# A change to a kernel

A Trainium2 kernel in Tile. Each change is traced through the code before it is run; then its result is given, and at the end why.

## The inputs

From the reference program:

~~~python
kernel_name = 'mk_decoder_preln_d1_seqx_r8_d90bc3'
~~~

The reference program's inputs, by name, type and shape:

~~~text
x: float32 [64, 64, 128]
ctx_1024: float32 [64, 64, 128]
L0_attn_W_DQ: float32 [128, 32]
L0_attn_b_DQ: float32 [32]
L0_attn_W_UQ: float32 [32, 1024]
L0_attn_b_UQ: float32 [1024]
L0_attn_W_DKV: float32 [128, 32]
L0_attn_b_DKV: float32 [32]
L0_attn_W_UK: float32 [32, 1024]
L0_attn_b_UK: float32 [1024]
L0_attn_W_UV: float32 [32, 1024]
L0_attn_b_UV: float32 [1024]
L0_attn_W_QR: float32 [32, 256]
L0_attn_b_QR: float32 [256]
L0_attn_W_KR: float32 [128, 32]
L0_attn_b_KR: float32 [32]
L0_attn_W_O: float32 [1024, 128]
L0_attn_b_O: float32 [128]
L0_xattn_Wg: float32 [128, 8]
L0_xattn_bg: float32 [8]
L0_xattn_W1: float32 [8, 128, 512]
L0_xattn_b1: float32 [8, 512]
L0_xattn_W2: float32 [8, 512, 128]
L0_xattn_b2: float32 [8, 128]
L0_ffn_gate_w: float32 [32, 128]
L0_ffn_gate_bias: float32 [32]
L0_ffn_w_gate: float32 [32, 64, 128]
L0_ffn_w_up: float32 [32, 64, 128]
L0_ffn_w_down: float32 [32, 128, 64]
L0_ffn_sh_gate: float32 [128, 128]
L0_ffn_sh_up: float32 [128, 128]
L0_ffn_sh_down: float32 [128, 128]
~~~

## The kernel

This version passes the check below. Parts that the changes do not touch are left out, as marked.

~~~python
import math
from contextlib import ExitStack
import concourse.bass as bass
import concourse.tile as tile
from concourse import mybir
from concourse.masks import make_identity
from concourse._compat import with_exitstack
F32 = mybir.dt.float32
F32R = mybir.dt.float32r
BF16 = mybir.dt.bfloat16
I32 = mybir.dt.int32
U32 = mybir.dt.uint32
DRAM = bass.MemoryType.DRAM
AF = mybir.ActivationFunctionType
ALU = mybir.AluOpType
AX = mybir.AxisListType
PSUM = bass.MemoryType.PSUM
P = 128
D = 128
B, S = 64, 64
TOK = B * S
TB = 512
NBLK = TOK // TB
NB = TB // S
NT = TB // P
NTT = TOK // P
H = 8
NQ = H // 2
DC = 32
DK = DC + 1
KA = DC + 2 * DK
HG = 3
NG = (H + HG - 1) // HG
EX = 8
TOPK = 2
XT = 512
XC = XT // P
NX = (TOPK * TOK + EX * (XT - 1)) // XT
FC = 4
ER = 32
NCH = ER // 2
GR = 8
EPS = 1e-5
NEVER = -3.0e38
@with_exitstack
def decoder_kernel(ctx: ExitStack, tc: tile.TileContext, a: dict, out: bass.AP):
    nc = tc.nc
    wp = ctx.enter_context(tc.tile_pool(name="weights", bufs=1))
    sm = ctx.enter_context(tc.tile_pool(name="small", bufs=1))
    dram = ctx.enter_context(tc.tile_pool(name="dram", bufs=1, space=DRAM))
    def load(pool, name, shape, src=None, eng=None):
        t = pool.tile(shape, F32, tag=name, name=name)
        (eng or nc.sync).dma_start(out=t, in_=a[name] if src is None else src)
        return t
    def in_tiles(ap, blk):
        return ap[blk * TB : (blk + 1) * TB, :].rearrange("(n p) d -> p n d", p=P)
    xs = wp.tile([P, NTT, D], F32, tag="xs", name="xs")
    def xblk(blk):
        return xs[:, blk * NT : (blk + 1) * NT, :]
    nc.sync.dma_start(out=xblk(0), in_=in_tiles(a["x"], 0))
    ident = wp.tile([P, P], F32, tag="ident", name="ident")
    make_identity(nc, ident)
    neg_half = wp.tile([P, NT], F32, tag="neg_half", name="neg_half")
    nc.gpsimd.memset(neg_half, -0.5)
    def per_row(ap, shape):
        return ap.unsqueeze(ap.ndim).to_broadcast(shape)
    def pair(pool, name, shape):
        return [pool.tile(shape, F32R, tag=name + x, name=name + x) for x in "hl"]
    def split(hi, lo, src, hi_eng=None, lo_eng=None):
        if hi_eng is nc.vector:
            nc.vector.tensor_copy(hi, src)
        else:
            nc.scalar.copy(hi, src)
        (lo_eng or nc.vector).tensor_tensor(lo, src, hi, ALU.subtract)
    def mm3(out, w, x, start, stop):
        nc.tensor.matmul(out, lhsT=w[0], rhs=x[0], start=start, stop=False)
        nc.tensor.matmul(out, lhsT=w[0], rhs=x[1], start=False, stop=False)
        nc.tensor.matmul(out, lhsT=w[1], rhs=x[0], start=False, stop=stop)
    def moments(x):
        nt = x.shape[1]
        stats = sm.tile([P, NT, 6], F32, tag="stats", name="stats", bufs=2)
        mv = sm.tile([P, NT, 2], F32, tag="mv", name="mv", bufs=3)
        for n in range(nt):
            nc.vector.bn_stats(stats[:, n, :], x[:, n, :])
            nc.vector.bn_aggr(mv[:, n, :], stats[:, n, :])
        ve = sm.tile([P, NT], F32, tag="ve", name="ve", bufs=2)
        nc.vector.tensor_scalar(ve[:, 0:nt], mv[:, 0:nt, 1], EPS, None, ALU.add)
        rstd = sm.tile([P, NT], F32, tag="rstd", name="rstd", bufs=3)
        nc.gpsimd.tensor_tensor(rstd[:, 0:nt], ve[:, 0:nt], neg_half[:, 0:nt], ALU.pow)
        return mv, rstd
    def scaled(x, mv, rstd, pool, tag, bufs):
        xn = pool.tile([P, x.shape[1], D], F32, tag=tag, name=tag, bufs=bufs)
        for n in range(x.shape[1]):
            nc.vector.tensor_scalar(xn[:, n, :], x[:, n, :], mv[:, n, 0:1], rstd[:, n : n + 1], ALU.subtract, ALU.mult)
        return xn
    def scaled_act(x, mv, rstd, pool, tag, bufs):
        n = x.shape[1]
        off = sm.tile([P, NT], F32, tag="off", name="off", bufs=2)
        nc.vector.scalar_tensor_tensor(off[:, 0:n], mv[:, 0:n, 0], -1.0, rstd[:, 0:n], ALU.mult, ALU.mult)
        xn = pool.tile([P, n, D], F32, tag=tag, name=tag, bufs=bufs)
        for i in range(n):
            nc.scalar.activation(
                xn[:, i, :], x[:, i, :], AF.Identity, bias=off[:, i : i + 1], scale=rstd[:, i : i + 1]
            )
        return xn
    def transposed(src, ps, tag, cols=NT):
        pt = ps.tile([D, cols * P], F32, tag=tag, name="pt")
        for n in range(cols):
            nc.tensor.transpose(pt[:, n * P : (n + 1) * P], src[:, n, :], ident)
        return pt
    def transposed_back(yT, ps, tag, cols=NT):
        pt = ps.tile([P, cols, D], F32, tag=tag, name="pt")
        for n in range(cols):
            nc.tensor.transpose(pt[:, n, :], yT[:, n * P : (n + 1) * P], ident)
        return pt
    def drain(g):
        for _ in g:
            pass
    def together(main, n_main, side, n_side):
        done = 0
        for i, _ in enumerate(main):
            while side is not None and done < (i + 1) * n_side / n_main:
                if next(side, "end") == "end":
                    side = None
                done += 1
        if side is not None:
            drain(side)
    slots = dram.tile([NX * XT, D], F32, tag="slots", name="slots")
    results = dram.tile([NX * XT, D], F32, tag="results", name="results")
    slot = [wp.tile([P, NTT], U32, tag=f"slot{k}", name=f"slot{k}") for k in range(TOPK)]
    weight = [wp.tile([P, NTT], F32, tag=f"weight{k}", name=f"weight{k}") for k in range(TOPK)]
    expert = wp.tile([P, NX], I32, tag="expert", name="expert")
    tri = wp.tile([P, EX * EX], F32, tag="tri", name="tri")
    ctx_a = ExitStack()
    wa = ctx_a.enter_context(tc.tile_pool(name="attn_w", bufs=1))
    aa = ctx_a.enter_context(tc.tile_pool(name="attn_a", bufs=2))
    ps = ctx_a.enter_context(tc.tile_pool(name="ps_attn", bufs=1, space=PSUM))
    rt = ctx_a.enter_context(tc.tile_pool(name="route", bufs=1))
    ctx_p = ExitStack()
    prep = ctx_p.enter_context(tc.tile_pool(name="prep", bufs=1))
    w_qk = load(prep, "w_qk", [P, H * (KA + DC + 1)])
    nc.sync.dma_start(out=xblk(1), in_=in_tiles(a["x"], 1))
    w_in = load(wa, "w_in", [P, KA + P + 2])
    w_cq, w_z = w_in[:, 0:KA], w_in[:, KA : KA + P]
    b_cq, b_z = (w_in[:, KA + P + i : KA + P + i + 1] for i in range(2))
    w_uq = w_qk[:, 0 : H * KA].rearrange("p (h c) -> p h c", c=KA)
    w_uk = w_qk[:, H * KA : H * (KA + DC)].rearrange("p (h c) -> p h c", c=DC)
    b_uk = w_qk[:, H * (KA + DC) :]
    m = prep.tile([P, H, KA], F32, tag="m_f", name="m_f")
    for r in (DC, 3 * DC):
        nc.sync.dma_start(out=m[r : r + DC], in_=a["w_qr"])
    own = load(prep, "own", [HG * DK, HG])
    w_vo = prep.tile([P, H * (S + D + 1)], F32, tag="w_vo", name="w_vo")
    w_uv = w_vo[:, 0 : H * (S + 1)].rearrange("p (h c) -> p h c", c=S + 1)
    w_o = w_vo[:, H * (S + 1) :].rearrange("p (h c) -> p h c", c=D)
    b_o = prep.tile([S + 1, D], F32, tag="b_o", name="b_o")
    nc.sync.dma_start(out=b_o[S : S + 1], in_=a["b_o"])
    wg = load(rt, "wg", [D, EX])
    bg = load(rt, "bg", [EX, 1])
    m_hl = pair(wa, "m", [P, H, DK])
    ms_hl = pair(prep, "ms", [P, H, KA])
    vo = wa.tile([S + 1, NQ, D], F32, tag="vo", name="vo")
    b_k = wa.tile([HG * DK, NG], F32, tag="b_k", name="b_k")
    bs_k = prep.tile([KA, H], F32, tag="bs_k", name="bs_k")
    CTX = 4
    def context(blk):
        t = rt.tile([D, TB], F32, tag="ctx", name="ctx", bufs=CTX)
        nc.sync.dma_start(out=t, in_=a["ctxT"][:, blk * TB : (blk + 1) * TB])
        return t
    ctxs = {b: context(b) for b in range(CTX)}
    nc.sync.dma_start(out=w_vo, in_=a["w_vo"])
    def groups():
        return [(g, HG * g, min(HG, H - HG * g)) for g in range(NG)]
    UB = 2
    units = [[0], [1]] + [[b, b + 1] for b in range(2, NBLK, UB)]
    kz2 = [wa.tile([KA, H, UB * NB, S], F32R, tag="kz0", name="kz0")]
    cq2 = [wa.tile([KA, UB * NB, 2, S], F32R, tag=f"cq{k}", name=f"cq{k}") for k in range(2)]
    zb2 = [wa.tile([P, UB * NB, 2, DC], F32, tag=f"zb{k}", name=f"zb{k}") for k in range(2)]
    az3 = [wa.tile([S + 1, NQ, P], F32, tag=f"az{k}", name=f"az{k}") for k in range(3)]
    def blank(k, eng):
        eng.memset(cq2[k].bitcast(F32)[:, :, 1, :], 0.0)
        eng.memset(zb2[k], 0.0)
    def place(blk):
        return (0 if blk < 2 else blk // UB % 2), blk % UB * NB
    def seqs(blk):
        return slice(place(blk)[1], place(blk)[1] + NB)
    SL = 5
    FILL = 4
    agenda = {}
    def plan(at, fn, *args):
        agenda.setdefault(at, []).append((fn, args))
    def prepare_scores():
        for i in range(2):
            hs = slice(i * H // 2, (i + 1) * H // 2)
            pm = ps.tile([DC, H // 2, KA], F32, tag="a", name="pm", bufs=2)
            for h in range(H // 2):
                g = i * H // 2 + h
                nc.tensor.matmul(pm[:, h, :], lhsT=w_uk[:, g, :], rhs=w_uq[:, g, :], start=True, stop=True)
            nc.vector.tensor_copy(m[0:DC, hs], pm)
            nc.scalar.copy(m[2 * DC : 3 * DC, hs], pm)
    def prepare_bias(half):
        if half == 0:
            held["b"] = ps.tile([KA, H], F32, tag="e", name="pbs")
        pb = held["b"]
        for h in range(half * H // 2, (half + 1) * H // 2):
            nc.tensor.matmul(pb[:, h : h + 1], lhsT=w_uq[:, h, :], rhs=b_uk[:, h : h + 1], start=True, stop=True)
        if half == 1:
            nc.vector.tensor_copy(bs_k, held.pop("b"))
    def prepare_packed():
        once = slice(DC, DC + DK)
        for t, ts in zip(m_hl, ms_hl):
            nc.vector.tensor_copy(t, ts[:, :, once])
        w1q = prep.tile([P, H, DK], F32, tag="w1q", name="w1q")
        nc.vector.tensor_copy(w1q, w_uq[:, :, once])
        pb = ps.tile([HG * DK, NG, HG], F32, tag="e", name="pb")
# ... lines 216 to 220 left out
        for g, h, n in groups():
            t = prep.tile([HG * DK, HG], F32, tag="b_own", name="b_own", bufs=NG)
            nc.vector.tensor_tensor(t[0 : n * DK, 0:n], pb[0 : n * DK, g, 0:n], own[0 : n * DK, 0:n], ALU.mult)
            nc.vector.tensor_reduce(b_k[0 : n * DK, g : g + 1], t[0 : n * DK, 0:n], AX.X, ALU.add)
    def prepare_values(q):
        pv = ps.tile([S + 1, D], F32, tag="e", name="pvo")
        for j in range(2):
            h = 2 * q + j
            nc.tensor.matmul(pv, lhsT=w_uv[:, h, :], rhs=w_o[:, h, :], start=j == 0, stop=j == 1)
        nc.scalar.copy(vo[:, q, :], pv)
        if q == 0:
            r = slice(S, S + 1)
            nc.vector.tensor_tensor(vo[r, 0, :], vo[r, 0, :], b_o[r], ALU.add)
    lns, xTs, zs, held, done = {}, {}, {}, {}, {('k', 0)}
    def ln_moments(blk, part):
        if part == 0:
            lns[blk] = [
                sm.tile(s, F32, tag=n, name=n, bufs=3)
# ... lines 239 to 244 left out
        elif part == 2:
            for n in range(NT):
                nc.vector.bn_aggr(mv[:, n, :], stats[:, n, :])
            nc.vector.tensor_scalar(rstd, mv[:, :, 1], EPS, None, ALU.add)
            nc.gpsimd.tensor_tensor(rstd, rstd, neg_half, ALU.pow)
        else:
            nc.vector.scalar_tensor_tensor(off, mv[:, :, 0], -1.0, rstd, ALU.mult, ALU.mult)
    def ln_scale(blk, part):
        if part == 0:
            held["xn", blk] = aa.tile([P, NT, D], F32, tag="xn", name="xn", bufs=2)
        _, _, rstd, off = lns[blk]
        for n in range(2 * part, 2 * part + 2):
            nc.scalar.activation(
                held["xn", blk][:, n, :], xblk(blk)[:, n, :], AF.Identity, bias=off[:, n : n + 1],
                scale=rstd[:, n : n + 1],
            )
    def x_turned(blk, part):
        if part == 0:
            held["x", blk] = transposed_in(held.pop(("xn", blk)))
        elif part == 1:
            xTs[blk] = aa.tile([D, TB], F32, tag="xT", name="xT", bufs=2)
            nc.scalar.copy(xTs[blk], held.pop(("x", blk)))
    def x_turned_copy(blk, part):
        if part == 1:
            x_turned(blk, part)
    def transposed_in(xn):
        pt = ps.tile([D, TB], F32, tag="a", name="pt", bufs=2)
        for n in range(NT):
            nc.tensor.transpose(pt[:, n * P : (n + 1) * P], xn[:, n, :], ident)
        return pt
    def queries(blk, part):
        cq = cq2[place(blk)[0]][:, seqs(blk), 0, :]
        if part == 0:
            pq = held["q", blk] = ps.tile([KA, NB, S], F32, tag="a", name="pq", bufs=2)
            nc.tensor.matmul(pq.rearrange("p b t -> p (b t)"), lhsT=w_cq, rhs=xTs[blk], start=True, stop=True)
        elif part == 1:
            nc.scalar.activation(cq, held["q", blk], AF.Identity, bias=b_cq[0:KA])
        else:
            pq = held.pop(("q", blk))
            done.add(('q', blk))
            nc.vector.scalar_tensor_tensor(cq[0:DC], pq[0:DC], b_cq[0:DC], cq[0:DC], ALU.add, ALU.subtract)
    def z_unit(blk):
        return blk // UB if blk > 1 else -blk
    def latents(blk, part):
        unit = z_unit(blk)
        if part == 0:
            if unit not in zs:
                zs[unit] = aa.tile([P, UB, TB], F32R, tag="z", name="z", bufs=2)
            pz = held["z", blk] = ps.tile([P, TB], F32, tag="a", name="pz", bufs=2)
            nc.tensor.matmul(pz, lhsT=w_z, rhs=xTs[blk], start=True, stop=True)
        z = zs[unit][:, blk % UB]
        if part == 1:
            nc.scalar.activation(z, held["z", blk], AF.Identity, bias=b_z)
        elif part == 2:
            pz = held.pop(("z", blk))
            nc.vector.scalar_tensor_tensor(z[S:P], pz[S:P], b_z[S:P], z[S:P], ALU.add, ALU.subtract)
    def head_keys(h, part):
        kz = kz2[0][:, h, seqs(0), :]
        if part == 0:
            pk = held["k", h] = ps.tile([KA, NB, S], F32, tag="bcbu"[h % 4], name="pks", bufs=2 - h % 2)
# ... lines 305 to 307 left out
        elif part == 1:
            nc.scalar.activation(kz, held["k", h], AF.Identity, bias=bs_k[:, h : h + 1])
        else:
            pk = held.pop(("k", h))
            r = slice(2 * DC, KA - 1)
            nc.vector.scalar_tensor_tensor(kz[r], pk[r], bs_k[r, h : h + 1], kz[r], ALU.add, ALU.subtract)
    def group_keys(u, g, i, part):
        h0, hn = HG * g, min(HG, H - HG * g)
        unit, rows, b = units[u], hn * DK, b_k[0 : hn * DK, g : g + 1]
        if part == 0:
            if i == 0:
                held["kk", u, g] = [
                    aa.tile([HG * DK, UB, TB], F32R, tag=f"kk{x}", name=f"kk{x}", bufs=2) for x in "hl"
                ]
            pk = held["pk", u, g, i] = ps.tile([HG * DK, TB], F32, tag="a", name="pk", bufs=2)
# ... lines 323 to 326 left out
        elif part == 1:
            nc.scalar.activation(
                held["kk", u, g][0][0:rows, i], held["pk", u, g, i][0:rows], AF.Identity, bias=b
            )
        else:
            pk, kk = held.pop(("pk", u, g, i)), held["kk", u, g]
            nc.vector.scalar_tensor_tensor(kk[1][0:rows, i], pk[0:rows], b, kk[0][0:rows, i], ALU.add, ALU.subtract)
            if i == len(unit) - 1:
                n, kz = len(unit), kz2[place(unit[0])[0]]
                all_seqs = slice(seqs(unit[0]).start, seqs(unit[-1]).stop)
                d = [dram.tile([HG * DK, UB * TB], F32, tag=f"kd{x}", name=f"kd{x}", bufs=3) for x in "hl"]
                for x, t in zip(d, kk):
                    nc.sync.dma_start(
                        out=x[0:rows, 0 : n * TB], in_=t[0:rows, 0:n].rearrange("c i t -> c (i t)").bitcast(F32)
                    )
                for r0, width, x in ((0, DC, d[0]), (DC, DK, d[0]), (DC + DK, DK, d[1])):
                    nc.sync.dma_start(
                        out=kz[r0 : r0 + width, h0 : h0 + hn, all_seqs, :].rearrange("c h b t -> c h (b t)").bitcast(F32),
                        in_=x[0:rows, 0 : n * TB].rearrange("(h c) t -> c h t", c=DK)[0:width],
                    )
                held.pop(("kk", u, g))
                if g == NG - 1:
                    done.update(('k', b) for b in unit)
    def block_values(blk, part):
        k, s0 = place(blk)
        if part == 0:
            pv = held["v", blk] = ps.tile([P, NT, DC], F32, tag="e", name="pv")
# ... lines 354 to 356 left out
        else:
            o = part - 1
            for j in range(2):
                nc.scalar.copy(
                    zb2[k][j * S : (j + 1) * S, s0 + o : s0 + NB : 2, j, :], held["v", blk][o * S : (o + 1) * S]
                )
            if o:
                held.pop(("v", blk))
                done.add(('v', blk))
    scale = 1.0 / math.sqrt(D + DC)
    prs, ats, atTs, pus, pos, pts = {}, {}, {}, {}, {}, {}
    def tile_place(t):
        k, s0 = place(t // NT)
        return k, s0 + t % NT * 2
    def scores(t):
        k, s0 = tile_place(t)
        assert {('q', t // NT), ('k', t // NT)} <= done, (t, done)
        prs[t] = ps.tile([P, H, S], F32, tag="b", name="pr", bufs=2)
        for i in range(2):
            nc.tensor.matmul(
                prs[t], lhsT=cq2[k].rearrange("p b k t -> p (b k t)")[:, (2 * s0 + i) * S : (2 * s0 + i + 2) * S],
                rhs=kz2[k][:, :, s0 + i, :], start=i == 0, stop=i == 1,
            )
    mxs, dens = {}, {}
    def largest(t):
        mxs[t] = sm.tile([P, H], F32, tag="amx", name="amx", bufs=2)
        nc.vector.tensor_reduce(mxs[t], prs[t], AX.X, ALU.max)
    def relative(t):
        shape = [P, H, S]
        ats[t] = aa.tile(shape, F32, tag="at", name="at", bufs=4)
        nc.vector.tensor_tensor(ats[t], prs.pop(t), per_row(mxs.pop(t), shape), ALU.subtract)
    def exponent(t):
        nc.scalar.activation(ats[t], ats[t], AF.Exp, scale=scale)
    def total(t):
        dens[t] = sm.tile([P, H], F32, tag="aden", name="aden", bufs=2)
        nc.vector.tensor_reduce(dens[t], ats[t], AX.X, ALU.add)
    def divided(t):
        nc.vector.reciprocal(dens[t], dens[t])
        nc.gpsimd.tensor_tensor(ats[t], ats[t], per_row(dens.pop(t), [P, H, S]), ALU.mult)
    def turned(t):
        pts[t] = ps.tile([P, NQ, P], F32, tag="c", name="pt_at")
        at = ats.pop(t)
        for _ in range(FILL):
            nc.tensor.matmul(pts[t].rearrange("p q t -> p (q t)"), lhsT=idle[:, 0:P], rhs=idle, start=True, stop=True)
        for q in range(NQ):
            nc.tensor.transpose(pts[t][:, q, :], at[:, 2 * q : 2 * q + 2, :].rearrange("p h t -> p (h t)"), ident)
    def turned_copy(t):
        atTs[t] = aa.tile([P, NQ, P], F32, tag="atT", name="atT")
        nc.scalar.copy(atTs[t], pts.pop(t))
    def values(t):
        k, s0 = tile_place(t)
        assert ('v', t // NT) in done, t
        pu = pus[t] = ps.tile([S, NQ, P], F32, tag="u", name="pu")
        atT = atTs.pop(t)
        for i in range(2):
            r = slice(i * S, (i + 1) * S)
            nc.tensor.matmul(
                pu[:, :, r], lhsT=zb2[k][:, s0 + i].rearrange("p j c -> p (j c)"), rhs=atT[:, :, r],
                start=True, stop=True,
            )
    def values_copy(t):
        nc.scalar.copy(az3[t % 3][0:S], pus.pop(t))
    def added(t):
        az = az3[t % 3]
        pos[t] = ps.tile([P, D], F32, tag="d", name="po")
        for q in range(NQ):
            nc.tensor.matmul(pos[t], lhsT=az[:, q, :], rhs=vo[:, q, :], start=q == 0, stop=q == NQ - 1)
    def summed(t):
        nc.vector.tensor_tensor(xs[:, t, :], pos.pop(t), xs[:, t, :], ALU.add)
    two, rows, todo, sent = {}, {}, [], []
    def two_group(t):
        return (t, 1) if t >= NTT - NT else (t // NT * NT, NT)
    def two_stats(t):
        g, n = two_group(t)
        if g == t:
            two[g] = [
                sm.tile(s, F32, tag=k, name=k, bufs=4)
                for k, s in (("t_mv", [P, NT, 2]), ("t_rstd", [P, NT]), ("t_off", [P, NT]))
            ]
            rows[g] = aa.tile([P, n, D], F32, tag=f"xo{n}", name="xo", bufs=4)
        stats = sm.tile([P, 6], F32, tag="t_stats", name="t_stats", bufs=2)
        nc.vector.bn_stats(stats, xs[:, t, :])
        nc.vector.bn_aggr(two[g][0][:, t - g, :], stats)
    def two_scale(g, n, part):
        mv, rstd, off = two[g]
        if part == 0:
            nc.vector.tensor_scalar(rstd[:, 0:n], mv[:, 0:n, 1], EPS, None, ALU.add)
            nc.gpsimd.tensor_tensor(rstd[:, 0:n], rstd[:, 0:n], neg_half[:, 0:n], ALU.pow)
        elif part == 1:
            nc.vector.scalar_tensor_tensor(off[:, 0:n], mv[:, 0:n, 0], -1.0, rstd[:, 0:n], ALU.mult, ALU.mult)
        else:
            i = part - 2
            nc.scalar.activation(
                rows[g][:, i, :], xs[:, g + i, :], AF.Identity, bias=off[:, i : i + 1], scale=rstd[:, i : i + 1]
            )
            todo.append((g, i))
    def send(g, i):
        for k in range(TOPK):
            d = nc.gpsimd.indirect_dma_start(
                out=slots[:, :], out_offset=bass.IndirectOffsetOnAxis(ap=slot[k][:, g + i : g + i + 1], axis=0),
                in_=rows[g][:, i, :], in_offset=None,
            )
            for j in sent:
                tc.declare_no_dep(d.ins, j.ins, reason="every slot is written once")
            sent.append(d)
    shape8 = [P, NTT, EX]
    def rt_tile(name, shape, dtype=F32):
        return rt.tile(shape, dtype, tag=name, name=name)
    lg, top, idx = rt_tile("lg", shape8), rt_tile("top8", shape8), rt_tile("idx8", shape8, U32)
    count, ones_b, tri_b = rt_tile("count", [P, 32]), rt_tile("ones_b", [P, P], BF16), rt_tile("tri_b", [P, P], BF16)
    zero = rt_tile("zero", [P, D])
    def routing_constants():
        nc.gpsimd.memset(ones_b, 1.0)
        nc.gpsimd.memset(tri_b, 1.0)
        nc.gpsimd.affine_select(
            out=tri_b, in_=tri_b, compare_op=ALU.is_gt, fill=0.0, base=0, pattern=[[1, P]], channel_multiplier=-1
        )
        nc.gpsimd.iota(count, [[1, 32]], channel_multiplier=0, allow_small_or_imprecise_dtypes=True)
        nc.gpsimd.memset(zero, 0.0)
    lgT = rt_tile("lgT", [EX, TOK // 2])
    def logits(blk, part):
        if part == 0:
            pl = held["l", blk] = ps.tile([EX, TB], F32, tag="d", name="pl")
            nc.tensor.matmul(pl, lhsT=wg, rhs=ctxs.pop(blk), start=True, stop=True)
            if blk + CTX < NBLK:
                ctxs[blk + CTX] = context(blk + CTX)
        elif part == 1:
            at = blk % 4 * TB
            nc.scalar.activation(lgT[:, at : at + TB], held.pop(("l", blk)), AF.Identity, bias=bg)
    def logits_turned(half):
        pl = ps.tile([P, NTT // 2, EX], F32, tag="e", name="plT")
        for n in range(NTT // 2):
            nc.tensor.transpose(pl[:, n, :], lgT[:, n * P : (n + 1) * P], ident[0:EX, 0:EX])
        nc.vector.tensor_copy(lg[:, half * NTT // 2 : (half + 1) * NTT // 2], pl)
    def best(blk):
        for n in range(blk * NT, (blk + 1) * NT):
            nc.vector.max(top[:, n, :], lg[:, n, :])
        for n in range(blk * NT, (blk + 1) * NT):
            nc.vector.max_index(idx[:, n, :], top[:, n, :], lg[:, n, :])
    def routing():
        ex = rt_tile("ex", [P, NTT])
        nc.vector.tensor_tensor(ex, top[:, :, 1], top[:, :, 0], ALU.subtract)
        best2 = rt_tile("best2", [P, TOPK, NTT])
        for k in range(TOPK):
            nc.vector.tensor_copy(best2[:, k, :], idx[:, :, k])
        yield
        nc.scalar.activation(ex, ex, AF.Exp)
        one = [rt_tile(f"one{k}", shape8) for k in range(TOPK)]
        numbers = count[:, 0:EX].unsqueeze(1).to_broadcast(shape8)
        for k in range(TOPK):
            nc.vector.tensor_tensor(one[k], numbers, per_row(best2[:, k, :], shape8), ALU.is_equal)
        mask = rt_tile("mask", shape8, BF16)
        nc.vector.tensor_tensor(mask, one[0], one[1], ALU.add)
        yield
        pp = ps.tile(shape8, F32, tag="e", name="pp")
# ... lines 512 to 514 left out
        )
        for s in range(1, NTT):
            nc.tensor.matmul(
                pp[:, s:].rearrange("p n e -> p (n e)"), lhsT=ones_b,
                rhs=mask[:, 0 : NTT - s].rearrange("p n e -> p (n e)"), start=False, stop=s == NTT - 1,
            )
        mine = rt_tile("mine", [P, EX])
        nc.vector.tensor_reduce(mine, mask.rearrange("p n e -> p e n"), AX.X, ALU.add)
        mine_b = rt_tile("mine_b", [P, EX], BF16)
        nc.vector.tensor_copy(mine_b, mine)
        pos = rt_tile("pos", shape8)
        nc.vector.tensor_copy(pos, pp)
        yield
        pn = ps.tile([P, EX], F32, tag="e", name="pn")
        nc.tensor.matmul(pn, lhsT=ones_b, rhs=mine_b, start=True, stop=True)
        square = [P, EX, EX]
        full = rt_tile("full", [P, EX])
        nc.vector.tensor_scalar(full, count[:, 0:EX], float(XT), None, ALU.mult)
        nc.vector.tensor_scalar(weight[0], ex, 1.0, None, ALU.add)
        nc.vector.reciprocal(weight[0], weight[0])
        nc.vector.tensor_tensor(weight[1], ex, weight[0], ALU.mult)
        yield
        tiles = rt_tile("tiles", [P, EX])
        nc.vector.tensor_copy(tiles, pn)
        t8 = rt_tile("t8", square)
        nc.vector.tensor_tensor(t8, per_row(tiles, square), full.unsqueeze(1).to_broadcast(square), ALU.is_gt)
        nc.vector.tensor_reduce(tiles, t8, AX.X, ALU.add)
        base = rt_tile("base", [P, EX])
        nc.vector.tensor_tensor(
            t8, tri.rearrange("p (e j) -> p e j", j=EX), tiles.unsqueeze(1).to_broadcast(square), ALU.mult
        )
        nc.vector.tensor_reduce(base, t8, AX.X, ALU.add)
# ... lines 547 to 551 left out
        for k in range(TOPK):
# ... lines 553 to 555 left out
            yield
        past = rt_tile("past", [P, NX, EX])
        nc.vector.tensor_tensor(
            past, per_row(count[:, 0:NX], [P, NX, EX]), tiles.unsqueeze(1).to_broadcast([P, NX, EX]), ALU.is_ge
        )
        ef = rt_tile("ef", [P, NX])
        nc.vector.tensor_reduce(ef, past, AX.X, ALU.add)
        nc.vector.tensor_scalar(expert, ef, float(EX - 1), None, ALU.min)
        yield
    def blank_slots(i):
        nc.sync.dma_start(
            out=slots[i * XT : (i + 1) * XT, :].rearrange("(p r) d -> p r d", p=P),
            in_=zero.unsqueeze(1).to_broadcast([P, XC, D]),
        )
    MANUAL = {mybir.EngineType.PE, mybir.EngineType.DVE, mybir.EngineType.Activation}
    manual = tc.manual_schedule(engines=MANUAL)
    manual.__enter__()
    idle = wp.tile([P, TB], BF16, tag="idle", name="idle")
    nc.vector.memset(idle, 0.0)
    def warm_up(n):
        warm = ps.tile([P, TB], F32, tag="u", name="warm")
        for i in range(n):
            nc.tensor.matmul(warm, lhsT=idle[:, 0:P], rhs=idle, start=True, stop=True)
    warm_up(12)
    tiny = sm.tile([P, 1], F32, tag="tiny", name="tiny")
# ... lines 581 to 584 left out
    whole = wa.tile([P, DC], F32R, tag="whole", name="whole")
    nc.gpsimd.tensor_tensor(whole, ident[:, 0:DC], ident[:, S : S + DC], ALU.add)
    blank(1, nc.gpsimd)
    for k in range(3):
        nc.gpsimd.memset(az3[k][S : S + 1], 1.0)
    routing_constants()
    ln_moments(0, 3)
    for i in range(2):
        ln_scale(0, i)
    for i in range(3):
        ln_moments(1, i)
    prepare_scores()
    prepare_bias(0)
    x_turned(0, 0)
    prepare_bias(1)
    x_turned(0, 1)
    latents(0, 0)
    ln_moments(1, 3)
    split(*ms_hl, m, hi_eng=nc.vector)
    ln_scale(1, 0)
    ln_scale(1, 1)
    latents(0, 1)
    queries(0, 0)
    latents(0, 2)
    x_turned(1, 0)
    queries(0, 1)
    queries(0, 2)
    jobs = [(head_keys, h) for h in range(H)]
    jobs[4:4] = [(x_turned_copy, 1)]
    jobs[7:7] = [(latents, 1)]
    for i in range(len(jobs) + 2):
        for part in (2, 1, 0):
            if 0 <= i - part < len(jobs):
                fn, x = jobs[i - part]
                fn(x, part)
    scores(0)
    for i in range(3):
        block_values(0, i)
    prepare_packed()
    nc.sync.dma_start(out=tri, in_=a["tri"].partition_broadcast(P))
    nc.sync.dma_start(out=xs[:, 2 * NT : 4 * NT, :], in_=a["x"][2 * TB : 4 * TB, :].rearrange("(n p) d -> p n d", p=P))
    def job(at, fn, *args):
        plan(at, fn, *args, 0)
        plan(at + 1, fn, *args, 1)
        plan(at + 3, fn, *args, 2)
    def plan_ln(at, blk):
        for i in range(4):
            plan(at + (0, 1, 2, 4)[i], ln_moments, blk, i)
        for i in range(2):
            plan(at + 6 + i, ln_scale, blk, i)
    def plan_values(at, blk):
        for i in range(3):
            plan(at + i, block_values, blk, i)
    def plan_unit(u, at):
        unit = units[u]
        for g in range(NG):
            for i in range(len(unit)):
                job(at, group_keys, u, g, i)
                at += STEP
        for b in unit:
            job(at, queries, b)
            plan_values(at + 1, b)
            at += STEP
        return at
    def plan_start(at, unit):
        for i, b in enumerate(unit):
            plan_ln(at - 9 + 4 * i, b)
        for fn in (x_turned, latents):
            for b in unit:
                job(at, fn, b)
                at += STEP
        return at
    STEP = 2
    at = max(plan_unit(1, 0), 8)
    for i, b in enumerate(units[2]):
        plan_ln(2 * i, b)
    plan(at - 2, lambda: nc.sync.dma_start(out=xs[:, 4 * NT :, :], in_=a["x"][4 * TB :, :].rearrange("(n p) d -> p n d", p=P)))
    for fn in (x_turned, latents):
        for b in units[2]:
            job(at, fn, b)
            at += STEP
    for u in range(2, len(units)):
        at = max(at + 1, units[u - 1][0] * NT * SL + 1 if u > 2 else 0)
        at = plan_unit(u, at)
        if u + 1 < len(units):
            at = max(at + 2, units[u - 1][0] * NT * SL + 20)
            at = plan_start(at, units[u + 1])
    for q in range(NQ):
        plan((1, 3, 5, 11)[q], prepare_values, q)
    for b in range(NBLK):
        job(b + 1 + b // 4, logits, b)
    plan(6, logits_turned, 0)
    def route():
        logits_turned(1)
        yield
        for b in range(NBLK):
            best(b)
            yield
        yield from routing()
    for i in range(NX):
        plan(2 + i // 2, blank_slots, i)
    routes = route()
    routed = False
    def each(fn, t):
        if 0 <= t < NTT:
            fn(t)
    def now(at):
        nonlocal routed
        for fn, args in agenda.pop(at, ()):
            fn(*args)
        if not routed and at >= ROUTE and not any(k[0] == "v" for k in held):
            routed = next(routes, "end") == "end"
    ROUTE = 12
    SENDS = 2
    t = 0
    while t < NTT + 5 or agenda:
        assert not agenda or min(agenda) >= SL * t, min(agenda)
        if t == 3:
            ctx_p.close()
            stg = ctx_a.enter_context(tc.tile_pool(name="staged", bufs=1))
            kz2.append(stg.tile([KA, H, UB * NB, S], F32R, tag="kz1", name="kz1"))
        each(values, t - 3)
        each(scores, t + 1)
        each(largest, t)
        now(SL * t)
        each(values_copy, t - 3)
        each(relative, t)
        each(turned, t - 2)
        now(SL * t + 1)
        each(exponent, t)
        each(turned_copy, t - 2)
        each(summed, t - 5)
        each(total, t - 1)
        now(SL * t + 2)
# ... lines 719 to 721 left out
        now(SL * t + 3)
        if 0 <= t - 5 < NTT:
            g, n = two_group(t - 5)
            if t - 5 == g + n - 1:
                for i, at in enumerate((4, 7, *range(8, 8 + n))):
                    plan(SL * t + at, two_scale, g, n, i)
        now(SL * t + 4)
        if routed:
            for _ in range(SENDS):
                if todo:
                    send(*todo.pop(0))
        t += 1
    manual.__exit__(None, None, None)
# ... lines 735 to 737 left out
    wf = ctx.enter_context(tc.tile_pool(name="ffn_w", bufs=1))
# ... lines 739 to 743 left out
    xa = ctx_x.enter_context(tc.tile_pool(name="expert_a", bufs=2))
    ps = ctx_x.enter_context(tc.tile_pool(name="ps_expert", bufs=2, space=PSUM))
    def ffn_weights():
        def one(pr, at, src):
            st = xa.tile([P, 512], F32, tag="st", name="st")
            if src.ndim == 2:
                v = st[:, 0 : src.shape[-1]]
            else:
                v = st[:, 0 : src.shape[-1] * src.shape[-2]].rearrange("p (c d) -> p c d", d=src.shape[-1])
            nc.sync.dma_start(out=v, in_=src)
            split(at(pr[0]), at(pr[1]), v)
        one(gate_w, lambda t: t, a["gate_w"])
        yield
        for k in [NCH, *range(0, NCH, 4)]:
            s = slice(k, k + (1 if k == NCH else 4))
            for pr, n in ((f_gate, "f_gate"), (f_up, "f_up"), (f_down, "f_down")):
                one(pr, lambda t: t[:, s, :], a[n][:, s, :])
                yield
    def fetch(i):
        e = nc.sync.value_load(expert[0:1, i : i + 1], min_val=0, max_val=EX - 1)
        st = xa.tile([P, 2, FC * P], F32, tag="ws", name="ws")
        nc.sync.dma_start(out=st[:, 0, :], in_=a["w1"][bass.ds(e, 1)].rearrange("o p f -> (o p) f"))
# ... lines 766 to 769 left out
        w = xa.tile([P, 2, 2, FC * P], F32R, tag="w", name="w", bufs=3)
        split(w[:, 0], w[:, 1], st, hi_eng=nc.vector, lo_eng=nc.gpsimd)
        b = xa.tile([P, FC + 1], F32, tag="b", name="b", bufs=3)
        nc.sync.dma_start(out=b, in_=a["b12"][bass.ds(e, 1)].rearrange("o p k -> (o p) k"))
        x = xa.tile([P, XC, D], F32, tag="x", name="x", bufs=3)
        nc.sync.dma_start(out=x, in_=slots[i * XT : (i + 1) * XT, :].rearrange("(p c) d -> p c d", c=XC))
        return w, b, x
    def expert_tiles():
        fetched = {i: fetch(i) for i in range(2)}
        xTs = {}
        def turn(i):
            pt = transposed(fetched[i][2], ps, "t", XC)
            xTs[i] = [xa.tile([D, XT], F32R, tag=f"xT{k}", name=f"xT{k}") for k in "hl"]
            split(*xTs[i], pt)
        turn(0)
        hs, pys = {}, {}
        def finish(i):
            yT = xa.tile([D, XT], F32, tag="yT", name="yT")
            nc.scalar.activation(yT, pys.pop(i), AF.Identity, bias=fetched[i][1][:, FC : FC + 1])
            return yT
        def store(i, yT):
            pt = transposed_back(yT, ps, "t", XC)
            y = xa.tile([P, XC, D], F32, tag="y", name="y")
            nc.scalar.copy(y, pt)
            nc.sync.dma_start(out=results[i * XT : (i + 1) * XT, :].rearrange("(p c) d -> p c d", c=XC), in_=y)
        def up(i, f):
            w, b, _ = fetched[i]
            ph = ps.tile([P, XT], F32, tag="ph", name="ph", bufs=3)
            s = slice(f * P, (f + 1) * P)
            mm3(ph, (w[:, 0, 0, s], w[:, 1, 0, s]), xTs[i], True, True)
            h = xa.tile([P, XT], F32, tag="h", name="h", bufs=3)
            nc.scalar.activation(h, ph, AF.Relu, bias=b[:, f : f + 1])
            hs[i, f] = [xa.tile([P, XT], F32R, tag=f"h{k}", name=f"h{k}", bufs=4) for k in "hl"]
            split(*hs[i, f], h, hi_eng=nc.vector if f % 2 else None)
        def down(i, f):
            if f == 0:
                pys[i] = ps.tile([D, XT], F32, tag="py", name="py")
            w = fetched[i][0]
            s = slice(f * P, (f + 1) * P)
            mm3(pys[i], (w[:, 0, 1, s], w[:, 1, 1, s]), hs.pop((i, f)), f == 0, f == FC - 1)
        steps = [(i, f) for i in range(NX) for f in range(FC)]
        lag = 2
        y = {}
        for k in range(len(steps) + lag + 3):
# ... lines 814 to 825 left out
            if k - lag - 2 >= 0 and (k - lag - 2) % FC == FC - 1 and (k - lag - 2) // FC < NX:
                i = (k - lag - 2) // FC
                store(i, y.pop(i))
                fetched.pop(i)
            yield
    together(expert_tiles(), NX * FC, ffn_weights(), 18)
    ctx_x.close()
    fa = ctx.enter_context(tc.tile_pool(name="ffn_a", bufs=2))
    ps = ctx.enter_context(tc.tile_pool(name="ps_ffn", bufs=1, space=PSUM))
    gathered = {}
    def gather(blk, n, k):
        if n == 0 and k == 0:
            gathered[blk] = [fa.tile([P, NT, D], F32, tag=f"g{k}", name=f"g{k}") for k in range(TOPK)]
        t = blk * NT + n
        nc.gpsimd.indirect_dma_start(
            out=gathered[blk][k][:, n, :], out_offset=None, in_=results[:, :],
            in_offset=bass.IndirectOffsetOnAxis(ap=slot[k][:, t : t + 1], axis=0),
        )
    CH = NCH + 1
    def chunk(q):
        blk, k = divmod(q, CH)
        return blk, (k if blk == NBLK - 1 else (k - 1) % CH)
    xTs, pts, cds, cs, pgu, gus, hs, accs = {}, {}, {}, {}, {}, {}, {}, {}
    def routed_weights(xT):
        shape = [P, NT, ER]
        def tiny(name, shape):
            return sm.tile(shape, F32, tag=name, name=name)
        pl = ps.tile(shape, F32, tag="t", name="pl")
        for n in range(NT):
            mm3(pl[:, n, :], [t[:, n * P : (n + 1) * P] for t in xT], gate_w, True, True)
        yield
        yield
        scores = tiny("scores", shape)
        nc.scalar.activation(scores, pl, AF.Sigmoid)
        yield
        sc = tiny("sc", shape)
# ... lines 862 to 868 left out
        yield
        best = tiny("best", [P, NT, GR])
        nc.vector.tensor_reduce(best.rearrange("p n g -> p (n g)"), pairs, AX.X, ALU.max)
        yield
        top4 = tiny("top4", [P, NT, GR])
        for n in range(NT):
            nc.vector.max(top4[:, n, :], best[:, n, :])
        yield
        nc.vector.memset(top4[:, :, 4:GR], NEVER)
        yield
        chosen = tiny("chosen", [P, NT, GR])
        for n in range(NT):
            nc.vector.match_replace(chosen[:, n, :], top4[:, n, :], best[:, n, :], NEVER)
        yield
        nc.vector.tensor_tensor(chosen, chosen, best, ALU.not_equal)
        yield
        masked = tiny("masked", shape)
# ... lines 886 to 915 left out
        pt = ps.tile([ER, TB], F32, tag="t", name="pt")
        for n in range(NT):
            nc.tensor.transpose(pt[:, n * P : (n + 1) * P], c[:, n, :], ident)
        yield
        cT = fa.tile([ER, TB], F32, tag="c32T", name="c32T")
        nc.scalar.copy(cT, pt)
        d = dram.tile([ER, TB], F32, tag="c32d", name="c32d", bufs=2)
        nc.sync.dma_start(out=d, in_=cT)
        yield d
    def warm_up(n):
        t = ps.tile([P, TB], F32, tag="ps", name="warm", bufs=6)
        for _ in range(n):
            nc.tensor.matmul(t, lhsT=idle[:, 0:P], rhs=idle, start=True, stop=True)
    WARM = (5, 5, 5, 2)
    def normal(blk, n):
# ... lines 931 to 937 left out
        stats = sm.tile([P, 6], F32, tag="fstats", name="fstats", bufs=2)
        nc.vector.bn_stats(stats, x)
        yield
        mv = sm.tile([P, 2], F32, tag="fmv", name="fmv", bufs=3)
        nc.vector.bn_aggr(mv, stats)
        yield
        rstd = sm.tile([P, 1], F32, tag="frstd", name="frstd", bufs=3)
        nc.vector.tensor_scalar(rstd, mv[:, 1:2], EPS, None, ALU.add)
        nc.gpsimd.tensor_tensor(rstd, rstd, neg_half[:, 0:1], ALU.pow)
        for _ in range(Y[0]):
            yield
        off = sm.tile([P, 1], F32, tag="foff", name="foff", bufs=2)
# ... lines 950 to 952 left out
        xn = fa.tile([P, D], F32, tag="xn", name="xn")
        nc.scalar.activation(xn, x, AF.Identity, bias=off, scale=rstd)
        for _ in range(Y[2]):
            yield
        if n == 0:
            xTs[blk] = [fa.tile([D, TB], F32R, tag=f"xT{k}", name=f"xT{k}", bufs=3) for k in "hl"]
            pts[blk] = ps.tile([D, TB], F32, tag="t", name="pt")
        s = slice(n * P, (n + 1) * P)
        pt = pts[blk][:, s]
        nc.tensor.transpose(pt, xn, ident)
        if blk == 0:
            warm_up(WARM[n])
# ... lines 965 to 971 left out
    APART = 3
    Y = (2, 2, 2, 2, 2)
    PARTS = 5 + sum(Y) + (NT - 1) * APART
    def start(blk):
        tiles = []
        for i in range(PARTS):
            if i % APART == 0 and i // APART < NT:
                tiles.append(normal(blk, i // APART))
            for g in list(tiles):
                if next(g, "end") == "end":
                    tiles.remove(g)
            yield
        for cds[blk] in routed_weights(xTs[blk]):
            yield
    def up(q):
        blk, k = chunk(q)
        pgu[q] = [ps.tile([P, TB], F32, tag="ps", name=n, bufs=6) for n in ("pg", "pu")]
        for p, w in zip(pgu[q], (f_gate, f_up)):
            mm3(p, (w[0][:, k, :], w[1][:, k, :]), xTs[blk], True, True)
    def gate(q):
        gus[q] = fa.tile([P, TB], F32, tag="g", name="g", bufs=GB)
        nc.scalar.activation(gus[q], pgu[q][0], AF.Silu)
    def gated(q):
        nc.vector.tensor_tensor(gus[q], gus[q], pgu.pop(q)[1], ALU.mult)
    def combine(blk, i):
        cs[blk, i] = fa.tile([P, 2, TB], F32, tag="c", name="c", bufs=3)
        rows = cds[blk].rearrange("(k j) t -> j k t", j=2)
        for j in range(2):
            nc.sync.dma_start(
                out=cs[blk, i][j * 64 : (j + 1) * 64], in_=rows[j, 2 * i : 2 * i + 2, :].partition_broadcast(64)
            )
    def weighted(q):
        blk, k = chunk(q)
        if k < NCH:
            nc.gpsimd.tensor_tensor(gus[q], gus[q], cs[blk, k // 2][:, k % 2, :], ALU.mult)
    def high(q):
        hs[q] = [fa.tile([P, TB], F32R, tag=f"h{i}", name=f"h{i}", bufs=8) for i in "hl"]
        nc.scalar.copy(hs[q][0], gus[q])
    def low(q):
        nc.vector.tensor_tensor(hs[q][1], gus.pop(q), hs[q][0], ALU.subtract)
    def down(q):
        blk, k = chunk(q)
        if q % CH == 0:
            accs[blk] = ps.tile([D, TB], F32, tag="acc", name="acc")
        mm3(accs[blk], (f_down[0][:, k, :], f_down[1][:, k, :]), hs.pop(q), q % CH == 0, q % CH == CH - 1)
    def end(blk):
        yT = fa.tile([D, TB], F32, tag="yT", name="yT", bufs=1)
        acc = accs.pop(blk)
        x, to = xblk(blk), in_tiles(out, blk)
        halves = 2 if blk == NBLK - 1 else 1
        width = NT // halves
        for i in range(halves):
            r = slice(i * width * P, (i + 1) * width * P)
            nc.scalar.copy(yT[:, r], acc[:, r])
        for _ in range(ENDS):
            yield
        pt = ps.tile([P, NT, D], F32, tag="t", name="pt")
        for i in range(halves):
            r = slice(i * width, (i + 1) * width)
            for n in range(i * width, (i + 1) * width):
                nc.tensor.transpose(pt[:, n, :], yT[:, n * P : (n + 1) * P], ident)
            nc.vector.tensor_tensor(x[:, r], pt[:, r], x[:, r], ALU.add)
            nc.sync.dma_start(out=to[:, r], in_=x[:, r])
        yield
    FAST = 9
    HOLD, RATE, START1, GB, OFF, ENDS = 7, 0.6, 4, 13, 4, 3
    def weigh_at(q):
        if 0 < q < CH:
            return max(q + 1, HOLD + int((q - 1) * RATE))
        return q + 1
    ctx.enter_context(tc.manual_schedule(engines={
        mybir.EngineType.PE, mybir.EngineType.DVE, mybir.EngineType.Activation, mybir.EngineType.Pool
    }))
# ... lines 1045 to 1057 left out
    NQC = NBLK * CH
    at = {}
    for q in range(NQC):
        w = weigh_at(q)
        for i, part in enumerate((weighted, high, low, down)):
            at.setdefault(w + (0, 2, 2, 4)[i], {}).setdefault(part, []).append(q)
        if chunk(q)[1] % 2 == 0 and chunk(q)[1] < NCH:
# ... lines 1065 to 1069 left out
    def parts():
        for g in list(starts):
            for _ in range(2 if s < FAST else 1):
                if g in starts and next(g, "end") == "end":
                    starts.remove(g)
# ... lines 1075 to 1113 left out
    def c(v):
        return np.ascontiguousarray(v)
    at, xa, ff = "L0_attn_", "L0_xattn_", "L0_ffn_"
    stack = [*range(DC), *range(DK), *range(DK)]
    def heads(w, b, width):
        return np.concatenate([w, b[None]], 0).reshape(DK, H, width).transpose(2, 1, 0)[:, :, stack]
    def flat(v):
        return v.reshape(P, -1)
    def column(v):
        return np.concatenate([v, np.zeros(P - len(v), f)])[:, None]
    def per_head(w):
        return w.reshape(DC, H, D).transpose(2, 1, 0)
# ... lines 1126 to 1131 left out
    b_dq, one = g[at + "b_DQ"], np.ones(1, f)
    def columns(routed, shared):
        m = np.concatenate([routed.reshape(ER * 64, D), shared], 0)
        return c(m.reshape(NCH + 1, P, D).transpose(2, 0, 1))
# ... lines 1136 to 1166 left out
def kernel(**inputs):
# ... lines 1168 to 1171 left out
    for name, v in laid_out(inputs).items():
        arrays[f"in_{name}"] = v
        aps[name] = nc.dram_tensor(f"in_{name}", v.shape, mybir.dt.from_np(v.dtype), kind="ExternalInput").ap()
    out = nc.dram_tensor("out_x", (TOK, D), F32, kind="ExternalOutput").ap()
# ... lines 1176 to 1180 left out
~~~

## The check

Each version is built for the chip and then run in the instruction-level simulator with its race detector on. The run must end, and the outputs must be finite and agree with the reference within bounds. A version can fail by a data race, a semaphore race, a deadlock, NaN or inf, wrong values, a read of memory that it has not written, or a refusal by the build. The simulator fills memory that was never written with NaN and refuses most reads of bytes that still belong to an earlier tile. Tile gives a tile its slot at its first write; tiles of one tag take their slots in the order in which the code first writes them, while other ready work may be reordered; a deadlock over slots is found when the kernel is built.

## Change 1, to the kernel above

~~~diff
--- before.py
+++ after.py
@@ -162,9 +162,9 @@
     vo = wa.tile([S + 1, NQ, D], F32, tag="vo", name="vo")
     b_k = wa.tile([HG * DK, NG], F32, tag="b_k", name="b_k")
     bs_k = prep.tile([KA, H], F32, tag="bs_k", name="bs_k")
-    CTX = 4
+    CTX = 6
     def context(blk):
-        t = rt.tile([D, TB], F32, tag="ctx", name="ctx", bufs=CTX)
+        t = prep.tile([D, TB], F32, tag="ctx", name="ctx", bufs=CTX)
         nc.sync.dma_start(out=t, in_=a["ctxT"][:, blk * TB : (blk + 1) * TB])
         return t
     ctxs = {b: context(b) for b in range(CTX)}
@@ -473,7 +473,10 @@
         )
         nc.gpsimd.iota(count, [[1, 32]], channel_multiplier=0, allow_small_or_imprecise_dtypes=True)
         nc.gpsimd.memset(zero, 0.0)
-    lgT = rt_tile("lgT", [EX, TOK // 2])
+    lgT = prep.tile([3 * DC, 3, TB], F32, tag="lgT", name="lgT")
+    def lg_place(blk):
+        r = blk % 3 * DC
+        return slice(r, r + EX), blk // 3
     def logits(blk, part):
         if part == 0:
             pl = held["l", blk] = ps.tile([EX, TB], F32, tag="d", name="pl")
@@ -481,12 +484,13 @@
             if blk + CTX < NBLK:
                 ctxs[blk + CTX] = context(blk + CTX)
         elif part == 1:
-            at = blk % 4 * TB
-            nc.scalar.activation(lgT[:, at : at + TB], held.pop(("l", blk)), AF.Identity, bias=bg)
+            r, c = lg_place(blk)
+            nc.scalar.activation(lgT[r, c, :], held.pop(("l", blk)), AF.Identity, bias=bg)
     def logits_turned(half):
         pl = ps.tile([P, NTT // 2, EX], F32, tag="e", name="plT")
         for n in range(NTT // 2):
-            nc.tensor.transpose(pl[:, n, :], lgT[:, n * P : (n + 1) * P], ident[0:EX, 0:EX])
+            r, c = lg_place((half * NTT // 2 + n) // NT)
+            nc.tensor.transpose(pl[:, n, :], lgT[r, c, n % NT * P : (n % NT + 1) * P], ident[r, r])
         nc.vector.tensor_copy(lg[:, half * NTT // 2 : (half + 1) * NTT // 2], pl)
     def best(blk):
         for n in range(blk * NT, (blk + 1) * NT):
@@ -612,6 +616,8 @@
     jobs = [(head_keys, h) for h in range(H)]
     jobs[4:4] = [(x_turned_copy, 1)]
     jobs[7:7] = [(latents, 1)]
+    for i, at in enumerate((1, 3, 5, 7, 9, 12, 14)):
+        jobs[at:at] = [(logits, i)]
     for i in range(len(jobs) + 2):
         for part in (2, 1, 0):
             if 0 <= i - part < len(jobs):
@@ -670,14 +676,17 @@
             at = max(at + 2, units[u - 1][0] * NT * SL + 20)
             at = plan_start(at, units[u + 1])
     for q in range(NQ):
-        plan((1, 3, 5, 11)[q], prepare_values, q)
-    for b in range(NBLK):
-        job(b + 1 + b // 4, logits, b)
-    plan(6, logits_turned, 0)
+        plan((4, 5, 11, 12)[q], prepare_values, q)
+    job(1, logits, 7)
     def route():
+        logits_turned(0)
+        yield
+        for b in range(NBLK // 2):
+            best(b)
+            yield
         logits_turned(1)
         yield
-        for b in range(NBLK):
+        for b in range(NBLK // 2, NBLK):
             best(b)
             yield
         yield from routing()
@@ -694,7 +703,7 @@
             fn(*args)
         if not routed and at >= ROUTE and not any(k[0] == "v" for k in held):
             routed = next(routes, "end") == "end"
-    ROUTE = 12
+    ROUTE = 2
     SENDS = 2
     t = 0
     while t < NTT + 5 or agenda:
~~~

### Trace

1. The diff, hunk by hunk.
 - `CTX` goes from 4 to 6; the `ctx` tiles move from `rt` to `prep`.
 - `lgT` moves from `rt` [8, 2048] to `prep` [96, 3, 512]; `lg_place` picks partitions `blk % 3 * 32` and column block `blk // 3`.
 - `logits` part 1 writes through `lg_place`; `logits_turned` reads `lgT[r, c, ...]` with `ident[r, r]` into `pl`, PSUM tag "e".
 - Seven `logits` jobs enter the prologue (tag "d").
 - `prepare_values` moves to 4, 5, 11, 12; `logits` 7 is planned at 1; both `logits_turned` calls run inside `route`.
 - `ROUTE` becomes 2.

2. Are the contexts all present when popped? `ctxs` starts with 0..5. `logits(0, 0)` pops 0 and calls `context(6)`; `logits(1, 0)` calls `context(7)`; block 2 gives 8 < 8, false. Context 6 takes context 0's slot after that matmul, which reads it first. Blocks 6 and 7 are popped later, so every key exists.

3. The job list after the insertions, by hand: h0 l0 h1 l1 h2 l2 h3 l3 X l4 h4 h5 l5 L l6 h6 h7, 17 entries. X is at 8, so its copy to `xTs[1]` runs at i=9. L part 0 runs at i=13, after it. `logits(x, 2)` matches no branch and does nothing.

4. Could tag "d" (one buffer) block? l3 runs part 0 at i=7 and part 1 at i=8; l4 runs part 0 at i=9. l5 is allocated at 12 and read at 13, l6 allocated at 14 and read at 15. Block 7 is allocated at `now(1)` and read at `now(2)`. The main loop's first `summed` is at t=5, so its `po` tiles lie far later. Each `pl` is drained before its successor. Head-key tags b, c, u keep their order, with h1 drained at i=4 before h5 takes c at i=11, and h3 drained at i=8 before h7 takes u at i=16.

5. When does `route` step? `plan_unit(1, 0)` puts group keys at 0, 2, 4, queries at 6, and `block_values(1)` at 7, 8, 9. The key `("v", 1)` is held after 7 and 8, gone after 9. So `logits_turned(0)` runs at 2, `best(0..3)` at 3, 4, 5, 6, nothing at 7 or 8, `logits_turned(1)` at 9, `best(4..7)` at 10..13. Block 7's logits are copied at 2, so every region read at 9 is written. `lgT` is last read at 9, and `ctx_p.close()` comes at t=3, at 15. No use survives the pool.

6. Is tag "e" taken twice? `pv` of block 1 is held over 7..9; `prepare_values` runs at 4, 5, 11, 12, outside it. At 9 the agenda drains `pv` before `route` allocates `plT`. In `routing`, `pn` is allocated at 17 and read at 18; unit 2's keys start at 17 and its `block_values` only at 30. No "e" allocation falls between. All `prepare_values` calls precede the close at 15, and `vo` is complete before the first use by `added`, whose call lies in left-out lines 719 to 721; its result is first consumed by `summed` at t=5.

7. Space: `rt` loses 4·2048 + 8192 = 16384 bytes. `prep` gains 6·2048 + 6144 = 18432, from about 21.4 KiB by its printed tiles to about 39 KiB, against 32 KiB for `kz1`, which follows it. The attention peak falls, so there is no space refusal.

8. Indices: blocks 0..7 map to (0,0) (32,0) (64,0) (0,1) (32,1) (64,1) (0,2) (32,2); none overlap. In half 1, n=0 gives block 4, at (32,1), with columns 0..127; n=15 gives block 7, columns 384..511. `ident[r, r]` is a diagonal block, hence an 8×8 identity, and its start partition equals that of the data. ScalarE's write from PSUM partitions 0..7 to SBUF 32..39 has the same shape of shift as the copy of `pm` into `m[2 * DC : 3 * DC]`. Values come out right if the writes land.

9. What do the new start partitions do on TensorE? The old transposes all read partitions 0..7. The new ones in `logits_turned(0)` read row start 0 for n=0..3, 32 for n=4..7, 64 for n=8..11 and 0 for n=12..15. Each contracts 8 rows, so each sits in one 32-row group. All write `pl[:, n, :]`: 16·8·4 = 512 bytes, one bank, all four quadrants. The Trainium skill's TensorE page says the row position follows the operands' start partition and that matmuls in distinct row groups run concurrently, about 4 ns apart.

10. Does something order n=3 (row tile 0) against n=4 (row tile 32)? Their columns differ, 24..31 and 32..39, so there is no byte dependency. Both are on TensorE, with only queue order between them. The PSUM page states that two TensorE writes from different row tiles of one tiling mode into one bank × quadrant collide, at four or more fp32 columns with an error; here there are eight. Completion in program order does not separate simultaneous accesses. Tile leaves exactly this pair unserialised: it tracks two engines on a bank, while two TensorE instructions get only queue order. The boundaries n=3/4, 7/8, 11/12 all cross row tiles, and half 1 (rows 32, 64, 0, 32) repeats it. This suspicion stays open.

11. Do earlier sends meet unfinished blanking? `blank_slots` is emitted by 2 + 22//2 = 13, while sends need `todo`, filled only after t=8. The scatter depends on the tracked writes to `slots`. That one is ordered. Lines of `routing` that compute `slot` are left out, and the change does not touch them.

12. Weighing: names, slots, timing and space all close. The remaining fault is the transposes from row tiles 0, 32 and 64 into the single `plT` bank with no wait between them, first met in `logits_turned(0)`. It is expected to be reported as a PSUM bank conflict. The uncertainty is whether the detector models row-tile concurrency; if not, the version should pass.

Verdict before the run: it fails with a data race (chance of passing: 39 in 100).

### Result

The version failed with a data race.

~~~text
PsumBankConflict: PSUM bank conflict (core 0): PE WRITE(plT_415) and the earlier PE WRITE(plT_415) both use PSUM bank 3, partitions 0-31, and nothing orders them: the earlier instruction is PE instruction #94 and engine PE is only synchronized with PE instructions through #83. PSUM collision: two Tensor Engine matmuls from different row tiles (stationary operands at SBUF partitions 0 and 32, tiling mode 32x128) write the same PSUM bank quadrant (partitions 0-127 and 0-127) without ordering. The PE array runs different row tiles of one tiling mode concurrently; on trn2 this is NRT error 1004 (PSUM_COLLISION) at 4 or more fp32 columns per matmul and silently wrong sums at 1-2 columns.
Prior Instruction I-419 :  PE Matmult out=[dt.float32@plT_415_set+24:[[128, 128], [1, 8]]] in=[dt.float32@ident_65_set:[[128, 8], [1, 8]], dt.float32@lgT_147_set+384:[[1536, 8], [1, 128]]] start_tensor_calc=True stop_tensor_calc=True is_transpose=True tile_size=(32, 128) tile_position=(0, 0) 
Current Instruction I-420 :  PE Matmult out=[dt.float32@plT_415_set+32:[[128, 128], [1, 8]]] in=[dt.float32@ident_65_set+4128:[[128, 8], [1, 8]], dt.float32@lgT_147_set+49152:[[1536, 8], [1, 128]]] start_tensor_calc=True stop_tensor_calc=True is_transpose=True tile_size=(32, 128) tile_position=(32, 0) 
~~~

## Trying a fix

Step 10 found this fault: its n=3/4 boundary is I-419 at `plT_415_set+24`, row tile 0, against I-420 at `+32`, row tile 32, in bank 3. Each block needs its own `plT`; all eight banks are taken, so the blocks take turns on tag "e".

~~~diff
--- before.py
+++ after.py
@@ -488,9 +488,10 @@
             nc.scalar.activation(lgT[r, c, :], held.pop(("l", blk)), AF.Identity, bias=bg)
     def logits_turned(half):
-        pl = ps.tile([P, NTT // 2, EX], F32, tag="e", name="plT")
-        for n in range(NTT // 2):
-            r, c = lg_place((half * NTT // 2 + n) // NT)
-            nc.tensor.transpose(pl[:, n, :], lgT[r, c, n % NT * P : (n % NT + 1) * P], ident[r, r])
-        nc.vector.tensor_copy(lg[:, half * NTT // 2 : (half + 1) * NTT // 2], pl)
+        for blk in range(half * NBLK // 2, (half + 1) * NBLK // 2):
+            pl = ps.tile([P, NT, EX], F32, tag="e", name="plT")
+            r, c = lg_place(blk)
+            for n in range(NT):
+                nc.tensor.transpose(pl[:, n, :], lgT[r, c, n * P : (n + 1) * P], ident[r, r])
+            nc.vector.tensor_copy(lg[:, blk * NT : (blk + 1) * NT, :], pl)
     def best(blk):
         for n in range(blk * NT, (blk + 1) * NT):
~~~

Each `plT` now holds four transposes from one row tile. The next block's first write needs the single "e" slot, so it waits for the VectorE copy, which waited for those transposes; both boundaries in each half and the next user of "e" are ordered. Transposes and copies alternate in program order, so no slot deadlock appears. PSUM space does not grow. The remaining risk is a later fault in the earlier routing that this error hid; a pass is likely. Chance of passing: 85 in 100.

The patched version passed the check.

The pass confirms the cure in the simulator; the patched version was not run on a chip. The waits added put the needed order at every boundary between row tiles, though each also waits for the VectorE copy, because the blocks share the one slot of tag "e". The packed `lgT` stays, but transposes of different blocks in a half can no longer overlap, and four copies per half replace one. Forecast, "both boundaries in each half": there are three. Cause, "Each block needs its own `plT`": a half's first and last block share a row tile and could share one.

## Why change 1 failed

The deciding rule is on the Trainium skill's PSUM page: two TensorE writes from different row tiles of one tiling mode may not be in one bank and quadrant at the same time, and queue order does not keep them apart. Before the change every logits transpose read partitions 0..7, hence one row tile, so queue order was enough. A chip would be harmed too: the page reports the collision as measured on trn2, so the check alone is not what objects.

The trace in hindsight. The forecast was right, by the right cause. Steps 9 and 10 decided it.

One number is off. Step 7, "from about 21.4 KiB by its printed tiles": the printed tiles sum to 21424 bytes, which is 20.9 KiB. Adding 18432 gives 39856 bytes, 38.9 KiB, so its "about 39 KiB" stands.

The result settles step 12's doubt whether the detector models row tiles: it does. Steps 6 and 11 leaned on left-out lines for the call of `added` and for `slot`; the patched version's pass showed no fault there. The failing run stopped at the first boundary, so the others were not tried without the added waits.

To carry over. When TensorE operands use at most 64 rows and start at different partitions among 0, 32, 64 and 96, list the row tile of each matmul or transpose and check that no two different row tiles of one tiling mode write the same PSUM bank and quadrant with only queue order between them, even at disjoint columns.
